# A change to a kernel

A Trainium2 kernel in raw Bass. Each change is traced through the code before it is run; then its result is given, and at the end why.

## The inputs

From the reference program:

~~~python
kernel_name = 'mk_xattn_ffn_d1_seqx_r2_817f7c'
~~~

The reference program's inputs, by name, type and shape:

~~~text
x: float32 [4, 1024, 512]
ctx_1024: float32 [4, 1024, 512]
L0_ffn_W_r: float32 [512, 512]
L0_ffn_W_k: float32 [512, 512]
L0_ffn_W_v: float32 [512, 512]
L0_ffn_mu_r: float32 [512]
L0_ffn_mu_k: float32 [512]
~~~

## The kernel

This version passes the check below. Parts that the changes do not touch are left out, as marked.

~~~python
import concourse.bass as bass
from concourse import mybir
from contextlib import ExitStack
FP32 = mybir.dt.float32
BF16 = mybir.dt.bfloat16
FP16 = mybir.dt.float16
FP8 = mybir.dt.float8e5
FP8E4 = mybir.dt.float8e4
FP32R = mybir.dt.float32r
ALU = mybir.AluOpType
ACT = mybir.ActivationFunctionType
B, N, C = 4, 1024, 512
P = 128
KC = C // P
JT = N // P
SEG, W = P // B, N * B // P
SKEW = 3
LV = SEG // JT
PADR = SKEW * (LV - 1)
ROWS = N + PADR
TB = 64
NT = 1120
NBLK = -(-NT // TB)
LEN = [min(TB, NT - TB * k) for k in range(NBLK)]
RING = 2 * TB
RAW = 4
RR = 8
BIG = 1e30
GAIN = 2.0**113
INSIDE = 2.0**15
SPREAD, DIAG, UP = 2.0**-96, 2.0**-116, 2.0**-100
MAGIC = 12582912.0
NTILE = B * N // P
NIB = N // P
GT = 4
NG = NTILE // GT
FT = 2
FW = FT * P
FG = NTILE // FT
GB = JT // FT
XB = 4
assert NT % 2 == 0 and NT - 3 >= N - 1 + SKEW * (SEG - 1) and NBLK % 2 == 0 and N % TB == 0
MAP_AFTER = {(1, 3): (0, 1), (2, 3): (2,), (3, 3): (3,), (4, 2): (4,), (5, 1): (5,), (5, 3): (6,), (6, 2): (7,),
             (7, 0): (8,), (7, 3): (9,)}
PREP = {10: (7, 6), 11: (5, 4), 12: (3, 2), 13: (1, 0)}
WPREP = {14: range(0, 4), 15: range(4, 8), 16: range(8, 12)}
UC = 2
STAGES = tuple(range(N // P - UC, -1, -UC))
UNITS = [(c, b) for c in STAGES for b in range(B)]
EARLY = len(UNITS) - B
STAGE_BLOCK = [P * c // TB for c in STAGES]
UNIT_AT = {STAGE_BLOCK[u // B] - u % B: u for u in range(EARLY)}
BUILD_AFTER = {0: 1, 2: 2, 6: 3}
EBANK = (2, 3, 6, 7)
def pair(buf, r, lo, hi):
    ring = buf.shape[1]
    r %= ring
    if r == ring - 1:
        return buf[:, ring - 1::-(ring - 1), lo:hi]
    return buf[:, r:r + 2, lo:hi]
def pair_down(buf, r):
    r %= buf.shape[1]
    return buf[:, r:r + 2, W - 1::-1]
def dtw_ffn_kernel(nc, x, ctx_in, w_r, w_k, w_v, mu_r, mu_k, out):
    with ExitStack() as es:
        def sb(name, shape, dt=FP32):
            return es.enter_context(nc.sbuf_tensor(name, shape, dt))
        def sem(name):
            return es.enter_context(nc.semaphore(name))
        d_scr = nc.dram_tensor("d_scratch", (B * ROWS + NT - N, N), FP32, kind="Internal").ap()
        ch_scr = nc.dram_tensor("choice_scratch", (NBLK - 2, P, TB * (W + 1)), BF16, kind="Internal").ap()
        cnt_scr = nc.dram_tensor("count_scratch", (2 * P, NT), FP32, kind="Internal").ap()
        part_scr = nc.dram_tensor("part_scratch", (NIB, P, B, 2, C), FP32R, kind="Internal").ap()
        reg_a = sb("reg_a", [P, KC * B * N])
        with nc.sbuf_tensor("reg_b", [P, 30176], FP32) as reg_b:
            pass
        def operand(name, words):
            return sb(name, [P, words], FP32R)
        with nc.sbuf_tensor("before_halves", [P, 4096], FP32), nc.sbuf_tensor("halves", [P, 8 * C], FP32R) as halves:
# ... lines 80 to 95 left out
        tiny = sb("tiny", [P, 1])
# ... lines 97 to 103 left out
        sel = sb("sel", [3 * B, B, P], BF16)
        bbT = sb("bbT", [3 * B, N], BF16)
        work = sb("work", [P, 2 * C])
        aa = sb("aa", [P, 2, B])
        bb = sb("bb", [P, NTILE])
        bbr = sb("bbr", [P, 2, B])
        bs = sb("bs", [P, 2, B, 3], BF16)
        stat = sb("stat", [P, GT, 6])
        mv = sb("mv", [P, 2, GT, 2])
        sd = sb("sd", [P, 2, GT])
        rstd = sb("rstd", [P, 2, GT])
# ... lines 115 to 120 left out
        etmp = sb("etmp", [P, 4, C])
        def part(region, at, size, pattern=None, dt=FP32, **dims):
            a = region[:, at:at + size]
            if dt != FP32:
                a = a.bitcast(dt)
            return a.rearrange(pattern, **dims) if pattern else a
        xnT = part(reg_a, 0, KC * B * N, "p (k t) -> p k t", k=KC)
        acc = part(reg_a, 0, NTILE * C, "p (n c) -> p n c", n=NTILE)
        ctxn = [part(reg_b, 2048 * a, B * C, "p (b c) -> p b c", b=B) for a in range(2)]
        ctxT = [part(reg_b, 4096 + 2048 * a, KC * B * P, "p (k t) -> p k t", k=KC) for a in range(2)]
        dstage = part(reg_b, 8192, 2 * N, "p (a c) -> p a c", a=2)
        xs = [part(region, at, GT * C, "p (n c) -> p n c", n=GT) for region, at in
              ((reg_b, 10240), (reg_b, 20608), (reg_b, 27584), (etmp.rearrange("p a c -> p (a c)"), 0))]
        dring = part(reg_b, 12288, 2 * TB * (W + 1), "p (a t w) -> p a t w", a=2, t=TB)
        raw = part(reg_b, 16512, RAW * TB * W // 2, "p (t w) -> p t w", FP16, t=RAW * TB)
        raw_bytes = part(reg_b, 16512, RAW * TB * W // 2, "p (t w z) -> p t w z", FP8, t=RAW * TB, w=W)
        raw_up, raw_leaves = raw_bytes[:, :, :, 0], raw_bytes[:, :, :, 1]
        choice = part(reg_b, 20608, RING * (W + 1) // 2, "p (t w) -> p t w", BF16, t=RING)
        pitch = RING * (W + 2) // 2
        ring = part(reg_b, 22720, pitch, "p (t w) -> p t w", BF16, t=RING)
        ring_out = part(reg_b, 22720, pitch, "p (t w z) -> p t w z", FP8E4, t=RING, w=W + 2)[:, :, :, 1]
        both = part(reg_b, 22720, 2 * pitch, "p (q t w) -> p q t w", FP16, q=2, t=RING)
        left = both[:, 1]
        cun = part(reg_b, 27072, 2 * UC * P, "p (q i) -> p q i", q=2)
        zeros = part(reg_b, 22720, 2 * pitch)
        wnat = etmp[:, :, :]
        at = 6 * KC * C + 8 * UC * C + 6 * KC * FW
        xn2 = part(reg_b, at, FT * C, "p (q c) -> p q c", q=FT)
# ... lines 149 to 153 left out
        sqj = work[:, 0:C]
        dist = work[:, :]
        mix = etmp[:, 0:2, :].rearrange("p a (k t) -> p (a k) t", t=FW)
        ps = [es.enter_context(nc.psum_tensor(f"ps{n}", [P, 512], FP32)) for n in range(8)]
# ... lines 158 to 161 left out
        pad_written = sem("pad_written")
        x_loaded = [sem(f"x_loaded{g}") for g in range(JT)]
# ... lines 164 to 167 left out
        stats_ready = sem("stats_ready")
        sd_ready = sem("sd_ready")
        xn_ready = sem("xn_ready")
        bb_ready = sem("bb_ready")
        bs_ready = sem("bs_ready")
        bbt_in_psum = sem("bbt_in_psum")
        bbt_ready = sem("bbt_ready")
        turned_in_psum = sem("turned_in_psum")
        turned = sem("turned")
        aa_ready = sem("aa_ready")
        dve_step = sem("dve_step")
        d_in_psum = sem("d_in_psum")
        d_taken = sem("d_taken")
        d_staged = sem("d_staged")
        level_written = [sem(f"level_written{g}") for g in range(JT)]
        level_loaded = [sem(f"level_loaded{g}") for g in range(JT)]
        d_written = [sem("d_written0"), sem("d_written1")]
        d_loaded = [sem("d_loaded0"), sem("d_loaded1")]
        fwd_block = sem("fwd_block")
        choice_mapped = sem("choice_mapped")
        choice_written = [sem("choice_written0"), sem("choice_written1")]
        choice_loaded = [sem("choice_loaded0"), sem("choice_loaded1")]
# ... lines 190 to 236 left out
        x_level = x.rearrange("b (g p) c -> g p b c", p=P)
# ... lines 238 to 241 left out
        d_h = d_scr[0:B * ROWS].rearrange("(b i) c -> i b c", b=B)
        TURN_X = {g: GT * (g + (g > 0)) for g in range(JT)}
        TURN_CTX = {n: GT if n == 0 else GT * (JT + n) for n in range(NIB)}
        JOBS = JT + 2 * B * (NIB - 1)
        def written(n, b):
            o = B * (n - 1) + b
            return d_written[o % 2], 16 * (o // 2 + 1)
        def rows_needed(k):
            return min((TB * k + LEN[k] - 1) // P, NIB - 1)
        def lanes_from(b, lane, t, lanes, steps):
            q = SEG - 1 - lane
            return bass.AP(d_scr.tensor, (PADR + ROWS * b + t - SKEW * q) * N + W * q,
                           [[SKEW * N - W, lanes], [N, steps], [1, W]])
        block = es.enter_context(nc.Block())
        @block.sync
        def _(sp):
            def load_x(g):
                if g >= XB:
                    sp.wait_ge(turned_in_psum, TURN_X[g - XB] + GT)
                    sp.wait_ge(bb_ready, GT * (g - XB + 1))
                sp.dma_start(xs[g % XB], x_level[g]).then_inc(x_loaded[g], 16)
            def load_ctx(n):
                if n >= 2:
                    sp.wait_ge(turned_in_psum, TURN_CTX[n - 2] + B)
                    sp.wait_ge(aa_ready, B * (n - 1))
                sp.dma_start(ctxn[n % 2], ctx_h[n]).then_inc(ctx_loaded[n % 2], 16)
            def load_level(g):
                sp.wait_ge(level_written[g], 16)
                for k in range(2):
                    t = max(TB * k, SKEW * LV * g)
                    if t >= TB * (k + 1):
                        continue
                    first = k == 0 or t > TB
                    for b in range(B):
                        lane = SEG - LV * (g + 1)
                        sp.dma_start(dring[SEG * b + lane:SEG * b + lane + LV, k, t - TB * k:TB, 0:W],
                                     lanes_from(b, lane, t, LV, TB * (k + 1) - t))\
                          .then_inc(level_loaded[g] if first else d_loaded[1], 16)
            load_x(0)
            load_ctx(0)
            for g in range(1, XB):
                load_x(g)
            load_ctx(1)
            with nc.allow_non_contiguous_dma("mu, one value in each row"):
                for m, h in enumerate((mu_r, mu_k)):
                    sp.dma_start(mu[:, m, :], h.rearrange("(k p) -> p k", p=P)).then_inc(mu_loaded, 16)
            for g in range(JT):
                if g + XB < JT:
                    load_x(g + XB)
                if g == 0:
                    sp.wait_ge(pad_written, 16 * (B + 1))
                    sp.wait_ge(zero_ready, 1)
                load_level(g)
            load_ctx(2)
            load_ctx(3)
            at = 3
            for k in range(2, NBLK):
                sp.wait_ge(fwd_block, k)
                n = rows_needed(k)
                for b in range(B):
                    sp.wait_ge(*written(n, b))
                    sp.dma_start(dring[SEG * b:SEG * b + SEG, k % 2, 0:LEN[k], 0:W],
                                 lanes_from(b, 0, TB * k, SEG, LEN[k])).then_inc(d_loaded[k % 2], 16)
                while at < min(NIB - 1, n + 3):
                    at += 1
                    load_ctx(at)
                if k in PREP:
                    for c in PREP[k]:
                        if k == min(PREP) and c == PREP[k][0]:
                            sp.wait_ge(d_in_psum, JOBS)
                        q = NIB - 1 - c
                        if q >= 2:
# ... lines 314 to 322 left out
            def load_choice(k):
                sp.dma_start(choice[:, TB * (k % 2):TB * (k % 2) + TB, :].rearrange("p t w -> p (t w)"), ch_scr[k])\
                  .then_inc(choice_loaded[k % 2], 16)
# ... lines 326 to 351 left out
        def _(pool):
            steps = [0]
            def after(ins):
                steps[0] += 1
                ins.then_inc(pool_chain, 1)
                pool.wait_ge(pool_chain, steps[0])
# ... lines 358 to 366 left out
            after(pool.affine_select(out=sel[:, :, :], in_=sel[:, :, :], compare_op=ALU.is_ge, fill=0.0,
                                     base=2, pattern=[[3, B], [0, P]], channel_multiplier=-1))
            pool.memset(eps[:, :], 1e-5).then_inc(const_ready, 1)
            after(pool.memset(zeros, 0.0))
            for b in range(B):
                pool.dma_start(d_scr[ROWS * b:ROWS * b + PADR].rearrange("i c -> (i c)").rearrange("(p c) -> p c", p=P),
                               zeros[:, 0:PADR * N // P]).then_inc(pad_written, 16)
            pool.dma_start(d_scr[B * ROWS:B * ROWS + NT - N].rearrange("i c -> (i c)").rearrange("(p c) -> p c", p=P),
                           zeros[:, 0:(NT - N) * N // P]).then_inc(pad_written, 16)
            after(pool.memset(dring[:, :, :, :], 0.0))
            after(pool.memset(rrow[:, :, :], BIG))
            for b in range(B):
                after(pool.memset(dring[SEG * b:SEG * b + 1, :, :, W:W + 1], BIG))
# ... lines 380 to 396 left out
                q = padm[SEG * b:SEG * b + SEG, :]
                after(pool.affine_select(out=q, in_=q, compare_op=ALU.is_gt, fill=0.0,
                                         base=1 - SKEW * (SEG - 1), pattern=[[1, NT - N]], channel_multiplier=SKEW))
            pool.wait_ge(pad_written, 16 * (B + 1))
            r = (NT - 1) % RING
            after(pool.memset(ring[:, r, 1:W + 2], GAIN))
            for b in range(B):
                q = ring[SEG * b:SEG * b + SEG, r, W + 1:W + 2]
                after(pool.affine_select(out=q, in_=q, compare_op=ALU.not_equal, fill=-GAIN, base=1 - SEG,
                                         pattern=[[0, 1]], channel_multiplier=1))
            pool.wait_ge(turned_in_psum, TURN_X[1 + XB] + GT)
            pool.wait_ge(bb_ready, GT * (2 + XB))
            after(pool.memset(choice[:, :, W:W + 1], 0.0))
            pool.sem_inc(zero_ready, 1)
            def load_parts(u):
                c, b = UNITS[u]
                if u >= EARLY + 2:
                    pool.wait_ge(exp_in_psum, JT * (u - EARLY - 1))
                elif u >= 2:
                    pool.wait_ge(early_in_psum, JT * (u - 1))
                pool.dma_start(parts[u % 2], part_scr[c:c + UC, :, b].rearrange("i p q c -> p i q c"))\
                  .then_inc(parts_loaded[u % 2], 16)
# ... lines 419 to 424 left out
            def low_mix(g, m, dst):
                for h in range(2):
                    n = 4 * g + 2 * m + h
                    pool.wait_ge(mix_high, n + 1)
                    pool.tensor_tensor(dst[1][:, 2 * h:2 * h + 2], mix[:, 2 * h:2 * h + 2],
                                       dst[0][:, 2 * h:2 * h + 2].bitcast(FP32), ALU.subtract).then_inc(mix_split, 1)
# ... lines 431 to 444 left out
        def _(act):
            def first_deviation(g):
                act.wait_ge(stats_ready, g + 1)
                if g >= 2:
                    act.wait_ge(xn_ready, GT * (g - 1))
                act.activation(sd[:, g % 2], mv[:, g % 2, :, 1], ACT.Sqrt, bias=eps[:, 0:1]).then_inc(sd_ready, 1)
            def take_turned(q, dst):
                act.wait_ge(turned_in_psum, q + 1)
                act.activation(dst, ps[4 + q % 2][:, :].rearrange("p (k t) -> p k t", k=KC), ACT.Copy)\
                   .then_inc(turned, 1)
            def column_squares(g, b):
                n = GT * g + b
                act.wait_ge(xn_ready, n + 1)
                if n:
                    act.wait_ge(bb_ready, n)
                if g == 1 and b == 0:
                    act.wait_ge(aa_ready, B)
                act.activation(sqj, xs[g % XB][:, b], ACT.Square, accum_out=bb[:, n:n + 1]).then_inc(bb_ready, 1)
            def row_squares(n):
                act.wait_ge(ctx_loaded[n % 2], 16 * (n // 2 + 1))
                act.wait_ge(bb_ready, GT if n == 0 else NTILE)
                if n >= 2:
                    act.wait_ge(d_taken, JT + 2 * B * (n - 2))
                for b in range(B):
                    if B * n + b:
                        act.wait_ge(aa_ready, B * n + b)
                    act.activation(sqj, ctxn[n % 2][:, b], ACT.Square, accum_out=aa[:, n % 2, b:b + 1])\
                        .then_inc(aa_ready, 1)
            def take_level(g):
                for b in range(B):
                    take_turned(TURN_X[g] + b, xnT[:, :, N * b + P * g:N * b + P * g + P])
            def take_rows(n):
                if n >= 2:
                    act.wait_ge(d_in_psum, JT + 2 * B * (n - 2))
                for b in range(B):
                    take_turned(TURN_CTX[n] + b, ctxT[n % 2][:, :, P * b:P * b + P])
            def column_terms(g):
                act.wait_ge(bbt_in_psum, g + 1)
                act.activation(bbT[:, P * g:P * g + P], ps[6][0:3 * B, 0:P], ACT.Copy, scale=-0.5).then_inc(bbt_ready, 1)
            def level_out(g):
                if g >= 2:
                    act.wait_ge(level_written[g - 2], 16)
                act.wait_ge(d_in_psum, g + 1)
                act.wait_ge(aa_ready, B)
                dst = dstage[:, g % 2, 0:B * P]
                for b in range(B):
                    last = act.activation(dst[:, P * b:P * b + P], ps[g % 4][:, P * b:P * b + P], ACT.Relu,
                                          bias=aa[:, 0, b:b + 1], scale=-2.0)
                last.then_inc(d_taken, 1)
                act.wait_ge(d_taken, g + 1)
                act.activation(dst, dst, ACT.Sqrt, bias=tiny[:, 0:1]).then_inc(d_staged, 1)
                act.wait_ge(d_staged, g + 1)
                act.dma_start(d_h[PADR:PADR + P, :, P * g:P * g + P], dst.rearrange("p (b c) -> p b c", b=B))\
                   .then_inc(level_written[g], 16)
            def distances_out(n, b):
                o = B * (n - 1) + b
                if o < 2:
                    act.wait_ge(level_written[JT - 2 + o], 16)
                else:
                    act.wait_ge(d_written[o % 2], 16 * (o // 2))
                act.wait_ge(aa_ready, B * (n + 1))
                for h in range(2):
                    q = JT + 2 * o + h
                    act.wait_ge(d_in_psum, q + 1)
                    act.activation(dstage[:, o % 2, C * h:C * h + C], ps[q % 4][:, :], ACT.Relu,
                                   bias=aa[:, n % 2, b:b + 1], scale=-2.0).then_inc(d_taken, 1)
                act.wait_ge(d_taken, JT + 2 * o + 2)
                act.activation(dstage[:, o % 2, :], dstage[:, o % 2, :], ACT.Sqrt, bias=tiny[:, 0:1]).then_inc(d_staged, 1)
                act.wait_ge(d_staged, JT + o + 1)
                act.dma_start(d_h[PADR + P * n:PADR + P * n + P, b, :], dstage[:, o % 2, :])\
                   .then_inc(d_written[o % 2], 16)
            def map_choices(k):
                act.wait_ge(fwd_block, k + 2)
                if k >= 2:
                    act.wait_ge(choice_written[k % 2], 16 * (k // 2))
                act.activation(choice[:, TB * (k % 2):TB * (k % 2) + LEN[k], 0:W],
                               raw[:, TB * (k % RAW):TB * (k % RAW) + LEN[k], :], ACT.Relu, bias=magic[:, 2:3],
                               scale=SPREAD).then_inc(choice_mapped, 1)
                if k < NBLK - 2:
                    act.wait_ge(choice_mapped, k + 1)
                    act.dma_start(ch_scr[k], choice[:, TB * (k % 2):TB * (k % 2) + TB, :]
                                  .rearrange("p t w -> p (t w)")).then_inc(choice_written[k % 2], 16)
            act.wait_ge(const_ready, 1)
            act.activation(minus[:, :], ident[:, :], ACT.Copy, scale=-1.0).then_inc(minus_ready, 1)
            first_deviation(0)
            for b in range(B):
                column_squares(0, b)
            take_level(0)
            first_deviation(1)
            take_rows(0)
            row_squares(0)
            for g in range(1, JT):
                if g + 1 < JT:
                    first_deviation(g + 1)
                for b in range(B):
                    column_squares(g, b)
                take_level(g)
                column_terms(g - 1)
                level_out(g - 1)
            take_rows(1)
            column_terms(JT - 1)
            level_out(JT - 1)
            row_squares(1)
            act.wait_ge(zero_ready, 2)
            for n in range(1, NIB):
                for b in range(B):
                    distances_out(n, b)
                    if b == 1 and n + 1 < NIB:
                        take_rows(n + 1)
                    if b == 2 and n + 1 < NIB:
                        row_squares(n + 1)
                    for k in MAP_AFTER.get((n, b), ()):
                        map_choices(k)
            def split_rows(c):
                q = B * (NIB - 1 - c)
                m = NIB + NIB - 1 - c
                act.wait_ge(ctx_loaded[c % 2], 16 * (m // 2 + 1))
                for b in range(B):
                    if q >= B:
                        act.wait_ge(halves_written[b], 16 * (q // B))
                    act.activation(halves[:, b, 0], ctxn[c % 2][:, b], ACT.Copy).then_inc(halves_high, 1)
                for b in range(B):
                    act.wait_ge(halves_in_psum, q + b + 1)
                    act.activation(halves[:, b, 1], ps[6 + b % 2][:, :], ACT.Copy).then_inc(halves_low, 1)
                    act.wait_ge(halves_low, q + b + 1)
                    act.dma_start(part_scr[c, :, b].bitcast(FP32), halves[:, b].bitcast(FP32)).then_inc(halves_written[b], 16)
            def split_weights(n):
                at = (slice(None), n // KC, slice(None), slice(P * (n % KC), P * (n % KC) + P))
                bank = ps[6 + n % 2][:, :].rearrange("p (k t) -> p k t", k=KC)
                act.wait_ge(w_in_psum, n + 1)
                act.activation(wT[0][at], bank, ACT.Copy).then_inc(w_high, 1)
                act.wait_ge(w_rest, n + 1)
                act.activation(wT[1][at], bank, ACT.Copy).then_inc(w_split, 1)
# ... lines 578 to 587 left out
            def after(ins):
                steps[0] += 1
                ins.then_inc(dist_step, 1)
                act.wait_ge(dist_step, steps[0])
            def path_part(u, i, step):
                b = u % B
                if step == 0:
                    after(act.activation(dist, iota1[:, :], ACT.Abs, bias=path[:, 0, i, b:b + 1], scale=2.0))
                elif step == 1:
                    after(act.activation(dist, dist, ACT.Relu, bias=path[:, 1, i, b:b + 1]))
                else:
                    act.activation(pm[u % 2][:, i], dist, ACT.Relu, bias=one[:, 0:1], scale=-1.0).then_inc(pm_ready, 1)
                    act.wait_ge(pm_ready, UC * u + i + 1)
# ... lines 601 to 637 left out
            def deviation(g):
                act.wait_ge(stats2_ready, g + 1)
                if g >= 2:
                    act.wait_ge(xn2_ready, FT * (g - 1))
                act.activation(sd[:, g % 2, 0:FT], mv[:, g % 2, 0:FT, 1], ACT.Sqrt, bias=eps[:, 0:1])\
                    .then_inc(sd2_ready, 1)
            def take_transposes(g):
                act.wait_ge(border_ready, g + 1)
                for n in range(FT * g, FT * g + FT):
                    act.wait_ge(t2_in_psum, n + 1)
                    act.activation(xT[:, :, 1 + P * (n % FT):1 + P * (n % FT) + P],
                                   ps[2 + n % 2][:, :].rearrange("p (k t) -> p k t", k=KC), ACT.Copy)\
                       .then_inc(t2_ready, 1)
            def high_mix(g, m, dst):
                if g:
                    act.wait_ge(r_in_psum if m else k_in_psum, FT * g)
                for h in range(2):
                    n = 4 * g + 2 * m + h
                    act.wait_ge(mix_ready, 2 * (n + 1))
                    act.activation(dst[0][:, 2 * h:2 * h + 2], mix[:, 2 * h:2 * h + 2], ACT.Copy).then_inc(mix_high, 1)
            def sigmoid(n):
                act.wait_ge(r_in_psum, n + 1)
                if n >= 2:
                    act.wait_ge(y_ready, n - 1)
                act.activation(sig[n % 2], ps[6][:, :], ACT.Sigmoid).then_inc(sig_ready, 1)
# ... lines 663 to 691 left out
        def _(pe):
            def turn(q, src):
                if q >= 2:
                    pe.wait_ge(turned, q - 1)
                for k in range(KC):
                    last = pe.transpose(ps[4 + q % 2][:, P * k:P * k + P], src[:, P * k:P * k + P], ident[:, :])
                last.then_inc(turned_in_psum, 1)
            def turn_level(g):
                for b in range(B):
                    pe.wait_ge(xn_ready, GT * g + b + 1)
                    turn(TURN_X[g] + b, xs[g % XB][:, b])
            def turn_rows(n):
                pe.wait_ge(ctx_loaded[n % 2], 16 * (n // 2 + 1))
                for b in range(B):
                    turn(TURN_CTX[n] + b, ctxn[n % 2][:, b])
            def level_distances(g):
                pe.wait_ge(bs_ready, g + 1)
                if g:
                    pe.wait_ge(bbt_ready, g)
                pe.matmul(ps[6][0:3 * B, 0:P], bs[:, g % 2].rearrange("p b j -> p (b j)"), identw[:, :], start=True, stop=True)\
                  .then_inc(bbt_in_psum, 1)
                pe.wait_ge(turned, max(TURN_X[g], TURN_CTX[0]) + B)
                if g >= 4:
                    pe.wait_ge(d_taken, g - 3)
                for b in range(B):
                    dst = ps[g % 4][:, P * b:P * b + P]
                    for k in range(KC):
                        pe.matmul(dst, ctxT[0][:, k, P * b:P * b + P], xnT[:, k, N * b + P * g:N * b + P * g + P],
                                  start=(k == 0), stop=False)
                    if b == 0:
                        pe.wait_ge(bbt_ready, g + 1)
                    last = pe.matmul(dst, sel[:, b, :], bbT[:, P * g:P * g + P], start=False, stop=True)
                last.then_inc(d_in_psum, 1)
            def distances(n, b):
                for h in range(2):
                    q = JT + 2 * (B * (n - 1) + b) + h
                    pe.wait_ge(d_taken, q - 3)
                    for k in range(KC):
                        pe.matmul(ps[q % 4][:, :], ctxT[n % 2][:, k, P * b:P * b + P],
                                  xnT[:, k, N * b + C * h:N * b + C * h + C], start=(k == 0), stop=False)
                    pe.matmul(ps[q % 4][:, :], sel[:, b, :], bbT[:, C * h:C * h + C], start=False, stop=True)\
                      .then_inc(d_in_psum, 1)
            pe.wait_ge(const_ready, 1)
            turn_level(0)
            turn_rows(0)
            for g in range(1, JT):
                turn_level(g)
                level_distances(g - 1)
            turn_rows(1)
            level_distances(JT - 1)
            for n in range(1, NIB):
                pe.wait_ge(turned, TURN_CTX[n] + B)
                for b in range(B):
                    distances(n, b)
                    if b == 1 and n + 1 < NIB:
                        turn_rows(n + 1)
            pe.wait_ge(minus_ready, 1)
            pe.wait_ge(bbt_ready, JT)
# ... lines 750 to 835 left out
            def transposes(g):
                for n in range(FT * g, FT * g + FT):
                    pe.wait_ge(xn2_ready, n + 1)
                    if n >= 2:
                        pe.wait_ge(t2_ready, n - 1)
                    for k in range(KC):
                        last = pe.transpose(ps[2 + n % 2][:, P * k:P * k + P], xn2[:, n % FT, P * k:P * k + P],
                                            ident[:, :])
                    last.then_inc(t2_in_psum, 1)
            def product(dst, a, at_a, b, at_b):
                terms = [(i, j, c) for c in range(KC) for i, j in ((0, 0), (0, 1), (1, 0))]
                for i, j, c in terms:
                    last = pe.matmul(dst, a[i][at_a(c)], b[j][at_b(c)], start=((i, j, c) == terms[0]),
                                     stop=((i, j, c) == terms[-1]))
                return last
# ... lines 851 to 884 left out
        def _(dve):
            steps = [0]
            def after(ins):
                steps[0] += 1
                ins.then_inc(dve_step, 1)
                dve.wait_ge(dve_step, steps[0])
            def stats(src, g, tiles, ready):
                for q in range(tiles):
                    last = dve.bn_stats(stat[:, q], src[:, q])
                after(last)
                for q in range(tiles):
                    last = dve.bn_aggr(mv[:, g % 2, q], stat[:, q])
                after(last)
                dve.sem_inc(ready, 1)
            def normalise(dst, src, g, tiles, sd_sem, ready):
                dve.wait_ge(sd_sem, g + 1)
                after(dve.reciprocal(rstd[:, g % 2, 0:tiles], sd[:, g % 2, 0:tiles]))
                for q in range(tiles):
                    dve.tensor_scalar(dst[:, q], src[:, q], mv[:, g % 2, q, 0:1], rstd[:, g % 2, q:q + 1],
                                      ALU.subtract, ALU.mult).then_inc(ready, 1)
            def split_squares(g):
                a = g % 2
                col = bb[:, GT * g:GT * g + GT]
                dve.wait_ge(bb_ready, GT * (g + 1))
                if g >= 2:
                    dve.wait_ge(bbt_in_psum, g - 1)
                after(dve.tensor_copy(bs[:, a, :, 0], col))
                after(dve.tensor_tensor(bbr[:, a], col, bs[:, a, :, 0], ALU.subtract))
                after(dve.tensor_copy(bs[:, a, :, 1], bbr[:, a]))
                after(dve.tensor_tensor(bs[:, a, :, 2], bbr[:, a], bs[:, a, :, 1], ALU.subtract))
                dve.sem_inc(bs_ready, 1)
            dve.wait_ge(const_ready, 1)
            after(dve.memset(mrow[:, :, :], BIG))
            for g in range(JT + 2):
                if g < JT:
                    dve.wait_ge(x_loaded[g], 16)
                    stats(xs[g % XB], g, GT, stats_ready)
                if 1 <= g <= JT:
                    normalise(xs[(g - 1) % XB], xs[(g - 1) % XB], g - 1, GT, sd_ready, xn_ready)
                if g >= 2:
                    split_squares(g - 2)
            dve.wait_ge(mu_loaded, 32)
            after(dve.tensor_scalar(omu[:, :, :], mu[:, :, :], -1.0, 1.0, ALU.mult, ALU.add))
            dve.wait_ge(zero_ready, 1)
            dve.sem_clear(dve_step)
            for t in range(NT):
                r = t % RR
                k = t // TB
                if t % (SKEW * LV) == 0 and t // (SKEW * LV) < JT:
                    dve.wait_ge(level_loaded[t // (SKEW * LV)], 16 * B)
                if t == TB:
                    dve.wait_ge(d_loaded[1], 16 * B * -(-TB // (SKEW * LV)))
                elif t % TB == 0 and k >= 2:
                    dve.wait_ge(d_loaded[k % 2], 16 * B * (k // 2 + (k % 2) * -(-TB // (SKEW * LV))))
                if t:
                    dve.wait_ge(dve_step, 4 * t - 1)
                if t % TB == 2 and k >= RAW:
# ... lines 942 to 969 left out
            def add_early(u, m):
                tile = JT * UNITS[u][1] + m
                if u < B:
                    dve.wait_ge(x_again[tile // GT], 16)
                else:
                    dve.wait_ge(early_taken, JT * (u - B) + m + 1)
                dve.wait_ge(early_in_psum, JT * u + m + 1)
                dve.tensor_tensor(acc[:, tile], acc[:, tile], ps[EBANK[m % 4]][:, :], ALU.add).then_inc(early_taken, 1)
# ... lines 978 to 1005 left out
            def build(b):
                if b < 2:
                    dve.wait_ge(early_in_psum, JT * (EARLY + b - 1))
                else:
                    dve.wait_ge(exp_in_psum, JT * (b - 1))
                for i in range(UC):
                    n = UC * b + i
                    if n:
                        dve.wait_ge(late_pm_ready, n)
                    after(dve.tensor_scalar(tpre, iota1[:, :], path[:, 1, i, b:b + 1], None, ALU.is_ge))
                    dve.scalar_tensor_tensor(pm[(EARLY + b) % 2][:, i], iota1[:, :], path[:, 0, i, b:b + 1],
                                             tpre, ALU.is_le, ALU.mult).then_inc(late_pm_ready, 1)
            def mid(g):
                if g == 0:
                    dve.wait_ge(early_taken, JT * EARLY)
                for n in range(FT * g, FT * g + FT):
                    dve.wait_ge(exp_in_psum, n + 1)
                    dve.tensor_tensor(acc[:, n], acc[:, n], ps[n % 2][:, :], ALU.add)\
                       .then_inc(xmid_ready, 1)
                dve.wait_ge(xmid_ready, FT * (g + 1))
                stats(acc[:, FT * g:FT * g + FT], g, FT, stats2_ready)
            def mid_norm(g):
                if g:
                    dve.wait_ge(t2_in_psum, FT * g)
                normalise(xn2, acc[:, FT * g:FT * g + FT], g, FT, sd2_ready, xn2_ready)
            def border(g):
                if g % GB == 0:
                    after(dve.memset(xT[:, :, 0:1], 0.0))
                else:
                    after(dve.tensor_copy(xT[:, :, 0:1], xT[:, :, FW:FW + 1]))
                dve.sem_inc(border_ready, 1)
# ... lines 1037 to 1049 left out
            def output(n):
                dve.wait_ge(sig_ready, n + 1)
                dve.wait_ge(v_in_psum, n + 1)
                dve.tensor_tensor(sig[n % 2], ps[7][:, :], sig[n % 2], ALU.mult).then_inc(rv_ready, 1)
                dve.wait_ge(rv_ready, n + 1)
                dve.tensor_tensor(acc[:, n], acc[:, n], sig[n % 2], ALU.add).then_inc(y_ready, 1)
# ... lines 1056 to 1079 left out
_INS = ["x", "ctx_1024", "L0_ffn_W_r", "L0_ffn_W_k", "L0_ffn_W_v", "L0_ffn_mu_r", "L0_ffn_mu_k"]
def kernel(**inputs):
# ... lines 1082 to 1087 left out
    for name in _INS:
        a = _np.ascontiguousarray(inputs[name])
        arrays[f"in_{name}"] = a
        args.append(nc.dram_tensor(f"in_{name}", a.shape, _mybir.dt.from_np(a.dtype), kind="ExternalInput").ap())
    out = nc.dram_tensor("out_y", (4, 1024, 512), _mybir.dt.float32, kind="ExternalOutput").ap()
# ... lines 1093 to 1095 left out
~~~

## The check

Each version is built for the chip and then run in the instruction-level simulator with its race detector on. The run must end, and the outputs must be finite and agree with the reference within bounds. A version can fail by a data race, a semaphore race, a deadlock, NaN or inf, wrong values, a read of memory that it has not written, or a refusal by the build. The simulator fills memory that was never written with NaN and refuses most reads of bytes that still belong to an earlier tile.

## Change 1, to the kernel above

~~~diff
--- before.py
+++ after.py
@@ -38,7 +38,6 @@
 FW = FT * P
 FG = NTILE // FT
 GB = JT // FT
-XB = 4
 assert NT % 2 == 0 and NT - 3 >= N - 1 + SKEW * (SEG - 1) and NBLK % 2 == 0 and N % TB == 0
 MAP_AFTER = {(1, 3): (0, 1), (2, 3): (2,), (3, 3): (3,), (4, 2): (4,), (5, 1): (5,), (5, 3): (6,), (6, 2): (7,),
              (7, 0): (8,), (7, 3): (9,)}
@@ -128,9 +127,9 @@
         acc = part(reg_a, 0, NTILE * C, "p (n c) -> p n c", n=NTILE)
         ctxn = [part(reg_b, 2048 * a, B * C, "p (b c) -> p b c", b=B) for a in range(2)]
         ctxT = [part(reg_b, 4096 + 2048 * a, KC * B * P, "p (k t) -> p k t", k=KC) for a in range(2)]
-        dstage = part(reg_b, 8192, 2 * N, "p (a c) -> p a c", a=2)
-        xs = [part(region, at, GT * C, "p (n c) -> p n c", n=GT) for region, at in
-              ((reg_b, 10240), (reg_b, 20608), (reg_b, 27584), (etmp.rearrange("p a c -> p (a c)"), 0))]
+        dstage = part(reg_b, 8192, 4 * C, "p (a c) -> p a c", a=4)
+        xs = [part(reg_b, at, GT * C, "p (n c) -> p n c", n=GT)
+              for at in (16512, 18560, 20608, 22656, 24704, 26752, 10240)] + [etmp[:, :, :]]
         dring = part(reg_b, 12288, 2 * TB * (W + 1), "p (a t w) -> p a t w", a=2, t=TB)
         raw = part(reg_b, 16512, RAW * TB * W // 2, "p (t w) -> p t w", FP16, t=RAW * TB)
         raw_bytes = part(reg_b, 16512, RAW * TB * W // 2, "p (t w z) -> p t w z", FP8, t=RAW * TB, w=W)
@@ -142,7 +141,6 @@
         both = part(reg_b, 22720, 2 * pitch, "p (q t w) -> p q t w", FP16, q=2, t=RING)
         left = both[:, 1]
         cun = part(reg_b, 27072, 2 * UC * P, "p (q i) -> p q i", q=2)
-        zeros = part(reg_b, 22720, 2 * pitch)
         wnat = etmp[:, :, :]
         at = 6 * KC * C + 8 * UC * C + 6 * KC * FW
         xn2 = part(reg_b, at, FT * C, "p (q c) -> p q c", q=FT)
@@ -168,7 +166,6 @@
         stats_ready = sem("stats_ready")
         sd_ready = sem("sd_ready")
         xn_ready = sem("xn_ready")
-        bb_ready = sem("bb_ready")
         bs_ready = sem("bs_ready")
         bbt_in_psum = sem("bbt_in_psum")
         bbt_ready = sem("bbt_ready")
@@ -181,8 +178,9 @@
         d_staged = sem("d_staged")
         level_written = [sem(f"level_written{g}") for g in range(JT)]
         level_loaded = [sem(f"level_loaded{g}") for g in range(JT)]
-        d_written = [sem("d_written0"), sem("d_written1")]
+        d_written = [sem(f"d_written{a}") for a in range(4)]
         d_loaded = [sem("d_loaded0"), sem("d_loaded1")]
+        late_loaded = sem("late_loaded")
         fwd_block = sem("fwd_block")
         choice_mapped = sem("choice_mapped")
         choice_written = [sem("choice_written0"), sem("choice_written1")]
@@ -243,9 +241,10 @@
         TURN_X = {g: GT * (g + (g > 0)) for g in range(JT)}
         TURN_CTX = {n: GT if n == 0 else GT * (JT + n) for n in range(NIB)}
         JOBS = JT + 2 * B * (NIB - 1)
-        def written(n, b):
-            o = B * (n - 1) + b
-            return d_written[o % 2], 16 * (o // 2 + 1)
+        def written(n, h, b):
+            o = 2 * B * (n - 1) + B * h + b
+            return d_written[o % 4], 16 * (o // 4 + 1)
+        LATE = P + SKEW * SEG // 2
         def rows_needed(k):
             return min((TB * k + LEN[k] - 1) // P, NIB - 1)
         def lanes_from(b, lane, t, lanes, steps):
@@ -256,10 +255,7 @@
         @block.sync
         def _(sp):
             def load_x(g):
-                if g >= XB:
-                    sp.wait_ge(turned_in_psum, TURN_X[g - XB] + GT)
-                    sp.wait_ge(bb_ready, GT * (g - XB + 1))
-                sp.dma_start(xs[g % XB], x_level[g]).then_inc(x_loaded[g], 16)
+                sp.dma_start(xs[g], x_level[g]).then_inc(x_loaded[g], 16)
             def load_ctx(n):
                 if n >= 2:
                     sp.wait_ge(turned_in_psum, TURN_CTX[n - 2] + B)
@@ -279,15 +275,13 @@
                           .then_inc(level_loaded[g] if first else d_loaded[1], 16)
             load_x(0)
             load_ctx(0)
-            for g in range(1, XB):
+            for g in range(1, JT):
                 load_x(g)
             load_ctx(1)
             with nc.allow_non_contiguous_dma("mu, one value in each row"):
                 for m, h in enumerate((mu_r, mu_k)):
                     sp.dma_start(mu[:, m, :], h.rearrange("(k p) -> p k", p=P)).then_inc(mu_loaded, 16)
             for g in range(JT):
-                if g + XB < JT:
-                    load_x(g + XB)
                 if g == 0:
                     sp.wait_ge(pad_written, 16 * (B + 1))
                     sp.wait_ge(zero_ready, 1)
@@ -295,13 +289,27 @@
             load_ctx(2)
             load_ctx(3)
             at = 3
+            half = SEG // 2
             for k in range(2, NBLK):
                 sp.wait_ge(fwd_block, k)
                 n = rows_needed(k)
-                for b in range(B):
-                    sp.wait_ge(*written(n, b))
-                    sp.dma_start(dring[SEG * b:SEG * b + SEG, k % 2, 0:LEN[k], 0:W],
-                                 lanes_from(b, 0, TB * k, SEG, LEN[k])).then_inc(d_loaded[k % 2], 16)
+                if k == 2:
+                    for b in range(B):
+                        sp.wait_ge(*written(n, 0, b))
+                        sp.dma_start(dring[SEG * b + half:SEG * b + SEG, 0, :, 0:W],
+                                     lanes_from(b, half, TB * k, half, TB)).then_inc(d_loaded[0], 16)
+                        sp.dma_start(dring[SEG * b:SEG * b + half, 0, 0:LATE - TB * k, 0:W],
+                                     lanes_from(b, 0, TB * k, half, LATE - TB * k)).then_inc(d_loaded[0], 16)
+                    for b in range(B):
+                        sp.wait_ge(*written(n, 1, b))
+                        sp.dma_start(dring[SEG * b:SEG * b + half, 0, LATE - TB * k:TB, 0:W],
+                                     lanes_from(b, 0, LATE, half, TB * (k + 1) - LATE)).then_inc(late_loaded, 16)
+                else:
+                    for b in range(B):
+                        sp.wait_ge(*written(n, 0, b))
+                        sp.wait_ge(*written(n, 1, b))
+                        sp.dma_start(dring[SEG * b:SEG * b + SEG, k % 2, 0:LEN[k], 0:W],
+                                     lanes_from(b, 0, TB * k, SEG, LEN[k])).then_inc(d_loaded[k % 2], 16)
                 while at < min(NIB - 1, n + 3):
                     at += 1
                     load_ctx(at)
@@ -367,13 +375,12 @@
             after(pool.affine_select(out=sel[:, :, :], in_=sel[:, :, :], compare_op=ALU.is_ge, fill=0.0,
                                      base=2, pattern=[[3, B], [0, P]], channel_multiplier=-1))
             pool.memset(eps[:, :], 1e-5).then_inc(const_ready, 1)
-            after(pool.memset(zeros, 0.0))
+            after(pool.memset(dring[:, :, :, :], 0.0))
             for b in range(B):
                 pool.dma_start(d_scr[ROWS * b:ROWS * b + PADR].rearrange("i c -> (i c)").rearrange("(p c) -> p c", p=P),
-                               zeros[:, 0:PADR * N // P]).then_inc(pad_written, 16)
+                               dring[:, 0, 0:3, 0:PADR * N // P // 3]).then_inc(pad_written, 16)
             pool.dma_start(d_scr[B * ROWS:B * ROWS + NT - N].rearrange("i c -> (i c)").rearrange("(p c) -> p c", p=P),
-                           zeros[:, 0:(NT - N) * N // P]).then_inc(pad_written, 16)
-            after(pool.memset(dring[:, :, :, :], 0.0))
+                           dring[:, 0, 0:(NT - N) * N // P // W, 0:W]).then_inc(pad_written, 16)
             after(pool.memset(rrow[:, :, :], BIG))
             for b in range(B):
                 after(pool.memset(dring[SEG * b:SEG * b + 1, :, :, W:W + 1], BIG))
@@ -397,15 +404,13 @@
                 q = padm[SEG * b:SEG * b + SEG, :]
                 after(pool.affine_select(out=q, in_=q, compare_op=ALU.is_gt, fill=0.0,
                                          base=1 - SKEW * (SEG - 1), pattern=[[1, NT - N]], channel_multiplier=SKEW))
-            pool.wait_ge(pad_written, 16 * (B + 1))
+            pool.wait_ge(turned_in_psum, TURN_X[3] + GT)
             r = (NT - 1) % RING
             after(pool.memset(ring[:, r, 1:W + 2], GAIN))
             for b in range(B):
                 q = ring[SEG * b:SEG * b + SEG, r, W + 1:W + 2]
                 after(pool.affine_select(out=q, in_=q, compare_op=ALU.not_equal, fill=-GAIN, base=1 - SEG,
                                          pattern=[[0, 1]], channel_multiplier=1))
-            pool.wait_ge(turned_in_psum, TURN_X[1 + XB] + GT)
-            pool.wait_ge(bb_ready, GT * (2 + XB))
             after(pool.memset(choice[:, :, W:W + 1], 0.0))
             pool.sem_inc(zero_ready, 1)
             def load_parts(u):
@@ -452,17 +457,8 @@
                 act.wait_ge(turned_in_psum, q + 1)
                 act.activation(dst, ps[4 + q % 2][:, :].rearrange("p (k t) -> p k t", k=KC), ACT.Copy)\
                    .then_inc(turned, 1)
-            def column_squares(g, b):
-                n = GT * g + b
-                act.wait_ge(xn_ready, n + 1)
-                if n:
-                    act.wait_ge(bb_ready, n)
-                if g == 1 and b == 0:
-                    act.wait_ge(aa_ready, B)
-                act.activation(sqj, xs[g % XB][:, b], ACT.Square, accum_out=bb[:, n:n + 1]).then_inc(bb_ready, 1)
             def row_squares(n):
                 act.wait_ge(ctx_loaded[n % 2], 16 * (n // 2 + 1))
-                act.wait_ge(bb_ready, GT if n == 0 else NTILE)
                 if n >= 2:
                     act.wait_ge(d_taken, JT + 2 * B * (n - 2))
                 for b in range(B):
@@ -486,7 +482,7 @@
                     act.wait_ge(level_written[g - 2], 16)
                 act.wait_ge(d_in_psum, g + 1)
                 act.wait_ge(aa_ready, B)
-                dst = dstage[:, g % 2, 0:B * P]
+                dst = dstage[:, 2 * (g % 2)]
                 for b in range(B):
                     last = act.activation(dst[:, P * b:P * b + P], ps[g % 4][:, P * b:P * b + P], ACT.Relu,
                                           bias=aa[:, 0, b:b + 1], scale=-2.0)
@@ -496,23 +492,22 @@
                 act.wait_ge(d_staged, g + 1)
                 act.dma_start(d_h[PADR:PADR + P, :, P * g:P * g + P], dst.rearrange("p (b c) -> p b c", b=B))\
                    .then_inc(level_written[g], 16)
-            def distances_out(n, b):
-                o = B * (n - 1) + b
-                if o < 2:
-                    act.wait_ge(level_written[JT - 2 + o], 16)
+            def distances_out(n, h, b):
+                o = 2 * B * (n - 1) + B * h + b
+                if o < 4:
+                    act.wait_ge(level_written[JT - 2 + o // 2], 16)
                 else:
-                    act.wait_ge(d_written[o % 2], 16 * (o // 2))
+                    act.wait_ge(d_written[o % 4], 16 * (o // 4))
                 act.wait_ge(aa_ready, B * (n + 1))
-                for h in range(2):
-                    q = JT + 2 * o + h
-                    act.wait_ge(d_in_psum, q + 1)
-                    act.activation(dstage[:, o % 2, C * h:C * h + C], ps[q % 4][:, :], ACT.Relu,
-                                   bias=aa[:, n % 2, b:b + 1], scale=-2.0).then_inc(d_taken, 1)
-                act.wait_ge(d_taken, JT + 2 * o + 2)
-                act.activation(dstage[:, o % 2, :], dstage[:, o % 2, :], ACT.Sqrt, bias=tiny[:, 0:1]).then_inc(d_staged, 1)
+                dst = dstage[:, o % 4]
+                act.wait_ge(d_in_psum, JT + o + 1)
+                act.activation(dst, ps[(JT + o) % 4][:, :], ACT.Relu, bias=aa[:, n % 2, b:b + 1], scale=-2.0)\
+                   .then_inc(d_taken, 1)
+                act.wait_ge(d_taken, JT + o + 1)
+                act.activation(dst, dst, ACT.Sqrt, bias=tiny[:, 0:1]).then_inc(d_staged, 1)
                 act.wait_ge(d_staged, JT + o + 1)
-                act.dma_start(d_h[PADR + P * n:PADR + P * n + P, b, :], dstage[:, o % 2, :])\
-                   .then_inc(d_written[o % 2], 16)
+                act.dma_start(d_h[PADR + P * n:PADR + P * n + P, b, C * h:C * h + C], dst)\
+                   .then_inc(d_written[o % 4], 16)
             def map_choices(k):
                 act.wait_ge(fwd_block, k + 2)
                 if k >= 2:
@@ -527,8 +522,6 @@
             act.wait_ge(const_ready, 1)
             act.activation(minus[:, :], ident[:, :], ACT.Copy, scale=-1.0).then_inc(minus_ready, 1)
             first_deviation(0)
-            for b in range(B):
-                column_squares(0, b)
             take_level(0)
             first_deviation(1)
             take_rows(0)
@@ -536,25 +529,24 @@
             for g in range(1, JT):
                 if g + 1 < JT:
                     first_deviation(g + 1)
-                for b in range(B):
-                    column_squares(g, b)
                 take_level(g)
                 column_terms(g - 1)
                 level_out(g - 1)
-            take_rows(1)
             column_terms(JT - 1)
             level_out(JT - 1)
+            take_rows(1)
             row_squares(1)
             act.wait_ge(zero_ready, 2)
             for n in range(1, NIB):
-                for b in range(B):
-                    distances_out(n, b)
-                    if b == 1 and n + 1 < NIB:
+                for q in range(2 * B):
+                    distances_out(n, q // B, q % B)
+                    if q == 3 and n + 1 < NIB:
                         take_rows(n + 1)
-                    if b == 2 and n + 1 < NIB:
+                    if q == 5 and n + 1 < NIB:
                         row_squares(n + 1)
-                    for k in MAP_AFTER.get((n, b), ()):
-                        map_choices(k)
+                    if q % 2:
+                        for k in MAP_AFTER.get((n, q // 2), ()):
+                            map_choices(k)
             def split_rows(c):
                 q = B * (NIB - 1 - c)
                 m = NIB + NIB - 1 - c
@@ -699,7 +691,7 @@
             def turn_level(g):
                 for b in range(B):
                     pe.wait_ge(xn_ready, GT * g + b + 1)
-                    turn(TURN_X[g] + b, xs[g % XB][:, b])
+                    turn(TURN_X[g] + b, xs[g][:, b])
             def turn_rows(n):
                 pe.wait_ge(ctx_loaded[n % 2], 16 * (n // 2 + 1))
                 for b in range(B):
@@ -722,28 +714,27 @@
                         pe.wait_ge(bbt_ready, g + 1)
                     last = pe.matmul(dst, sel[:, b, :], bbT[:, P * g:P * g + P], start=False, stop=True)
                 last.then_inc(d_in_psum, 1)
-            def distances(n, b):
-                for h in range(2):
-                    q = JT + 2 * (B * (n - 1) + b) + h
-                    pe.wait_ge(d_taken, q - 3)
-                    for k in range(KC):
-                        pe.matmul(ps[q % 4][:, :], ctxT[n % 2][:, k, P * b:P * b + P],
-                                  xnT[:, k, N * b + C * h:N * b + C * h + C], start=(k == 0), stop=False)
-                    pe.matmul(ps[q % 4][:, :], sel[:, b, :], bbT[:, C * h:C * h + C], start=False, stop=True)\
-                      .then_inc(d_in_psum, 1)
+            def distances(n, h, b):
+                q = JT + 2 * B * (n - 1) + B * h + b
+                pe.wait_ge(d_taken, q - 3)
+                for k in range(KC):
+                    pe.matmul(ps[q % 4][:, :], ctxT[n % 2][:, k, P * b:P * b + P],
+                              xnT[:, k, N * b + C * h:N * b + C * h + C], start=(k == 0), stop=False)
+                pe.matmul(ps[q % 4][:, :], sel[:, b, :], bbT[:, C * h:C * h + C], start=False, stop=True)\
+                  .then_inc(d_in_psum, 1)
             pe.wait_ge(const_ready, 1)
             turn_level(0)
             turn_rows(0)
             for g in range(1, JT):
                 turn_level(g)
                 level_distances(g - 1)
+            level_distances(JT - 1)
             turn_rows(1)
-            level_distances(JT - 1)
             for n in range(1, NIB):
                 pe.wait_ge(turned, TURN_CTX[n] + B)
-                for b in range(B):
-                    distances(n, b)
-                    if b == 1 and n + 1 < NIB:
+                for q in range(2 * B):
+                    distances(n, q // B, q % B)
+                    if q == 3 and n + 1 < NIB:
                         turn_rows(n + 1)
             pe.wait_ge(minus_ready, 1)
             pe.wait_ge(bbt_ready, JT)
@@ -905,7 +896,8 @@
             def split_squares(g):
                 a = g % 2
                 col = bb[:, GT * g:GT * g + GT]
-                dve.wait_ge(bb_ready, GT * (g + 1))
+                after(dve.tensor_tensor(bbr[:, a], rstd[:, a], rstd[:, a], ALU.mult))
+                after(dve.scalar_tensor_tensor(col, mv[:, a, :, 1], float(C), bbr[:, a], ALU.mult, ALU.mult))
                 if g >= 2:
                     dve.wait_ge(bbt_in_psum, g - 1)
                 after(dve.tensor_copy(bs[:, a, :, 0], col))
@@ -915,14 +907,13 @@
                 dve.sem_inc(bs_ready, 1)
             dve.wait_ge(const_ready, 1)
             after(dve.memset(mrow[:, :, :], BIG))
-            for g in range(JT + 2):
+            for g in range(JT + 1):
                 if g < JT:
                     dve.wait_ge(x_loaded[g], 16)
-                    stats(xs[g % XB], g, GT, stats_ready)
-                if 1 <= g <= JT:
-                    normalise(xs[(g - 1) % XB], xs[(g - 1) % XB], g - 1, GT, sd_ready, xn_ready)
-                if g >= 2:
-                    split_squares(g - 2)
+                    stats(xs[g], g, GT, stats_ready)
+                if g:
+                    normalise(xs[g - 1], xs[g - 1], g - 1, GT, sd_ready, xn_ready)
+                    split_squares(g - 1)
             dve.wait_ge(mu_loaded, 32)
             after(dve.tensor_scalar(omu[:, :, :], mu[:, :, :], -1.0, 1.0, ALU.mult, ALU.add))
             dve.wait_ge(zero_ready, 1)
@@ -935,7 +926,9 @@
                 if t == TB:
                     dve.wait_ge(d_loaded[1], 16 * B * -(-TB // (SKEW * LV)))
                 elif t % TB == 0 and k >= 2:
-                    dve.wait_ge(d_loaded[k % 2], 16 * B * (k // 2 + (k % 2) * -(-TB // (SKEW * LV))))
+                    dve.wait_ge(d_loaded[k % 2], 16 * B * (k // 2 + (k % 2 * -(-TB // (SKEW * LV)) or 1)))
+                if t == LATE:
+                    dve.wait_ge(late_loaded, 16 * B)
                 if t:
                     dve.wait_ge(dve_step, 4 * t - 1)
                 if t % TB == 2 and k >= RAW:
~~~

### Trace

1. Hunks in order.
- XB goes. `dstage` becomes four slots of C. `xs` becomes eight buffers: reg_b words 16512, 18560, 20608, 22656, 24704, 26752, 10240, then etmp.
- `zeros` (22720, 2*pitch words) goes, and so does `bb_ready`. `d_written` becomes four, and `late_loaded` is new.
- `written` takes a half, and LATE = 128+48 = 176.
- SP: x loads have no waits. Block 2 loads in parts, later blocks wait on both halves.
- Pool: dring is cleared first and feeds the pad DMAs. The wait before the ring row is now TURN_X[3]+GT.
- ACT: column_squares goes, and distances_out works per half. PE: the same order, with turn_rows(1) after level_distances(7).
- DVE: bb comes from mv and rstd, the loop is shorter, and the waits at t%64==0 and t==LATE change.

2. Four-slot dstage. level_out uses slots 0 and 2 and waits `level_written[g - 2]`. distances_out for o=0,1 waits level_written[6], for o=2,3 level_written[7]. Slot 0 held g=6 and slot 2 held g=7, so each reuse is covered. Later, o=4 waits d_written[0] >= 16, and o=55 waits d_written[3] >= 208. One DMA is in flight per semaphore. The reader's `16 * (o // 4 + 1)` names that DMA exactly: n=1, h=0 gives 16, h=1 gives 32.

3. PSUM banks and order. PE job q = 8+o uses bank q%4 and waits d_taken >= q-3. ACT takes `ps[(JT + o) % 4]` after d_in_psum >= 8+o+1. Both walk h outer and b inner. Around the move, PE runs level_distances(7), then turn_rows(1), and ACT runs level_out(7), then take_rows(1). level_distances(7) needs turned >= 36, which take_level(7) supplies earlier. take_rows(2) waits d_in_psum 8, and take_rows(3) waits 16, when all row-1 jobs are done. No cycle appears.

4. Split load of block 2. Upper lanes 16..31 have q = 15..0, hence columns 0..511 and rows up to 191: half 0 of n=1. Lanes 0..15 have q = 31..16. For t < 176 the row is at most 175-48 = 127, from the level writes, all eight awaited by SP. Rows 128..143 come at t >= 176 and wait `written(1, 1, b)`.

d_loaded[0] gets 8 DMAs = 128, and DVE at k=2 waits 64*(1+1) = 128. At k=4 it waits 64*3 = 192, and 12 DMAs are done. At k=3 it waits 64*(1+6) = 448, from 24 part loads plus 4 = 28 DMAs. late_loaded reaches 64, as awaited. Values agree.

5. ACT blocks in map_choices; can that starve SP? After (1, 3), at q=7, all n=1 halves are issued. map 1 waits fwd_block 3 and its data are at most row block 1. At (7, 3), map 9 concerns block 9, rows up to 639, n=4. SP's load_ctx(4) waits for turn_rows(2) and row_squares(2), at q=3 and q=5 of n=1, before any map. No deadlock there.

6. Squares. Iteration g does stats(g), then normalise(g-1), then split_squares(g-1). mv and rstd of parity (g-1)%2 are intact. `(var * 512) * rstd^2` is the sum of squares of a zero-mean normalised row, var being population variance. Shapes are [P,4] throughout, and each producer has `after`. bs reuse keeps its bbt_in_psum wait. bbr holds rstd^2 and is rewritten only after the product has been read. The value is right within rounding.

7. Pad DMAs from dring. 72 = 3*24 and 768 = 24*32 words per partition, counts that match though the ranks differ. No page rule refuses that; the Trainium skill does not say what a builder demands of ranks. The BIG write goes to column W, and the DMAs read columns below W. SP writes dring only after pad_written 80. Closed as to races.

8. New xs against the forward buffers. raw is 16512..20608, under xs[0] and xs[1]. DVE's first forward step waits level_loaded[0], which follows level_distances(0), which PE issues after turn_level(1). PE finishes matmuls in program order, so both slots are free. choice is 20608..22720, under xs[2] and 64 words of xs[3]. Pool writes its last column after `turned_in_psum, TURN_X[3] + GT`, and ACT's maps follow zero_ready 2.

Ring row r = 1119 % 128 = 95 spans words 24335..24352, inside xs[3], also covered. Order holds; contents are the next question.

9. What did the ring hold before? `after(pool.memset(zeros, 0.0))` cleared 22720..27072, all of `both`: ring and left. The old xs ranges (10240..12288, 20608..22656, 27584..29632, etmp) left those words untouched. The ring thus stayed zero, apart from row 95.

Now xs[3] (22656..24704), xs[4] (24704..26752) and xs[5] (26752..28800) leave normalised fp32 x across ring and left. The only printed write to the ring afterwards is `pool.memset(ring[:, r, 1:W + 2], GAIN)` with its affine_selects, one row of 128.

10. Does the backward pass rewrite whole elements? `ring_out` is the FP8E4 view `[:, :, :, 1]`, only the high byte of each two-byte element. The reader `ring` is BF16, and `both` reads the same bytes as FP16. GAIN = 2^113 is bf16 0x7800, and 0x7800 as fp16 is 2^15 = INSIDE. The constants match only when the low byte is 0x00.

With a stale low byte 0xC0, 0x78C0 is bf16 1.5*2^114 and fp16 38912 instead of 32768. Marks read as fp16 would no longer equal INSIDE, so counts built from them would be off by up to about a quarter per mark. Border columns that the scan does not write would also hold old x bits.

11. Could an unseen line clear it? A full clear after the pool sets row 95 would destroy the seed row unless it skipped it. A full clear before, in the pool's omitted lines, would have met the old pad DMAs still reading `zeros`, since their wait came later. The lines that turn marks into counts are left out, so how they do it is not visible. A threshold instead of a sum would hide the low byte. The pairing of GAIN with INSIDE suggests a scaled sum.

12. Weighing. Semaphore counts, bank reuse and buffer order close. The fault met first is the lost zero background under ring. The accesses are ordered and the bytes were written, so no race or unwritten read is expected. Path counts should come out finite but wrong, moving the window masks and the output. NaN from odd bit patterns in border columns is the lesser possibility. The forecast is wrong values, with doubt resting on the unseen count and backward lines.

Verdict before the run: it gives wrong values (chance of passing: 30 in 100).

### Result

The version produced NaN or inf.

~~~text
NonfiniteError: reg_b has 1 nan elements, 0.78125%
~~~

## Trying a fix

Step 9 found it. One NaN of 128 elements, 0.78125%, is likely one stale 16-bit value in a one-column read under `both`. The repair must restore zeros there after `xs[3]` to `xs[5]` are turned, before row 95 is seeded; `TURN_X[5] + GT` orders that.

~~~diff
--- before.py
+++ after.py
@@ -405,5 +405,6 @@
                 after(pool.affine_select(out=q, in_=q, compare_op=ALU.is_gt, fill=0.0,
                                          base=1 - SKEW * (SEG - 1), pattern=[[1, NT - N]], channel_multiplier=SKEW))
-            pool.wait_ge(turned_in_psum, TURN_X[3] + GT)
+            pool.wait_ge(turned_in_psum, TURN_X[5] + GT)
+            after(pool.memset(part(reg_b, 22720, 2 * pitch), 0.0))
             r = (NT - 1) % RING
             after(pool.memset(ring[:, r, 1:W + 2], GAIN))
~~~

The memset covers words 22720 to 27072, as the removed one did, and the wait for 28 turned tiles frees all three x buffers beneath. Row 95 is seeded afterwards and `zero_ready` follows, so the later passes see the old background. PE reaches level 5 without `zero_ready`, so no cycle arises. The risk left is a second fault in the split loads or in left-out lines that the NaN hid. Chance of passing: 86 in 100.

The patched version passed the check.

The pass confirms that the zero background, restored once the x buffers are free, removes the NaN; the patched version was not run on a chip. The patch cures the fault. It gives up part of the change: `zero_ready` follows `TURN_X[5] + GT` instead of `TURN_X[3] + GT`. The one-column read, marked likely, is a guess at left-out lines. Memset and raised wait were run only together.

## Why change 1 failed

The deciding rule is that a buffer written in part and read beyond what was written needs a defined background; it follows from what the bytes hold, whatever the order of the accesses. Before the change the Pool clear supplied that background, and no `xs` slot overlapped it. By the code, a chip would hold the same stale bits and compute with them (not run).

The trace in hindsight. Steps 8 to 11 reached the cause; step 12 chose the wrong symptom. It called NaN from "odd bit patterns in border columns" the lesser possibility. Step 10 tried only one stale byte, 0xC0 under a written high byte 0x78, which is finite in both views. Its last sentence names border columns with old x bits, but it tried no bit pattern for such a wholly stale element, although step 9 had found 127 of 128 rows without a printed write. The dtype views make NaN a strong candidate: about one arbitrary 16-bit pattern in 32 is NaN or inf as FP16, and one in 256 as BF16. The low half of each stale fp32 word is close to an arbitrary pattern, so a wide enough read of the background is likely to meet one.

That map 9 waits for no block after block 9, as step 5 takes it, rests on lines left out, those that raise `fwd_block`. `act.wait_ge(fwd_block, k + 2)` asks for 11. If the semaphore counts finished blocks, blocks up to 10 matter, rows up to 703 and n=5. n=5 is issued before (7, 3), so step 5's conclusion stands. The run of the patched version showed no second fault.

To carry over. When a change removes a memset or moves a staging buffer, check which later views relied on what those bytes held before, here zeros, over the full overlap in words. If stale fp32 words are then read as FP16 or BF16, test whole arbitrary 16-bit patterns for NaN before forecasting finite wrong values.
